# A change to a kernel

A Trainium2 kernel in Tile for eight cores. Each change is traced through the code before it is run; then its result is given, and at the end why.

## The inputs

From the reference program:

~~~python
kernel_name = 'mk_seq_postln_d1_jaxref_r8_3d908b'
~~~

The reference program's inputs, by name, type and shape, before any split over the cores:

~~~text
L0_attn_x: bfloat16 [4, 1024, 128]
L0_attn_ln_w: bfloat16 [128]
L0_attn_ln_b: bfloat16 [128]
L0_attn_W_in: bfloat16 [128, 512]
L0_attn_conv_w: bfloat16 [256, 1, 4]
L0_attn_conv_b: bfloat16 [256]
L0_attn_W_xproj: bfloat16 [256, 136]
L0_attn_W_dt: bfloat16 [8, 256]
L0_attn_b_dt: bfloat16 [256]
L0_attn_A_log: bfloat16 [256, 64]
L0_attn_D: bfloat16 [256]
L0_attn_W_out: bfloat16 [256, 128]
L0_ffn_router_w: bfloat16 [4, 128, 4]
L0_ffn_router_b: bfloat16 [4, 4]
L0_ffn_ln_g: bfloat16 [4, 4, 128]
L0_ffn_ln_b: bfloat16 [4, 4, 128]
L0_ffn_w1: bfloat16 [4, 4, 128, 512]
L0_ffn_b1: bfloat16 [4, 4, 512]
L0_ffn_w2: bfloat16 [4, 4, 512, 128]
L0_ffn_b2: bfloat16 [4, 4, 128]
~~~

## The kernel

This version passes the check below.

~~~python
from contextlib import ExitStack
import concourse.bass as bass
import concourse.tile as tile
from concourse import mybir
from concourse.replica_groups import get_cc_xor_peer_info
DT = mybir.dt
F32, BF = DT.float32, DT.bfloat16
ALU = mybir.AluOpType
AF = mybir.ActivationFunctionType
AX = mybir.AxisListType
PSUM = bass.MemoryType.PSUM
T = 1024
NW = 34
TP = 1056
EPS = 1e-5
P8 = ("core_a", "core_b")
L0 = "L0_attn_"
LF = "L0_ffn_"
def input_shard_spec():
    return {
        L0 + "x": (P8, None, None),
        L0 + "W_dt": (None, "hbm"),
        L0 + "b_dt": ("hbm",),
        L0 + "A_log": ("hbm", None),
        L0 + "D": ("hbm",),
        L0 + "W_out": ("hbm", None),
    }
def _bc(ap, dim, n):
    a = [list(d) for d in ap.ap]
    a.insert(dim, [0, n])
    return bass.AP(ap.tensor, ap.offset, a)
def _ap(ap, dims):
    return bass.AP(ap.tensor, ap.offset, [list(ap.ap[0])] + [list(d) for d in dims])
def newton(V, pool, dst, var, n):
    a = pool.tile([128, n], F32, name="nw_a")
    b = pool.tile([128, n], F32, name="nw_b")
    y = pool.tile([128, n], F32, name="nw_y")
    V.tensor_scalar(a[:], var, EPS, None, op0=ALU.add)
    V.tensor_single_scalar(b[:].bitcast(DT.int32), a[:].bitcast(DT.int32), 1, op=ALU.arith_shift_right)
    V.tensor_scalar(y[:].bitcast(DT.int32), b[:].bitcast(DT.int32), -1.0, float(0x5F3759DF), op0=ALU.mult, op1=ALU.add)
    for k in range(3):
        V.tensor_tensor(b[:], y[:], y[:], ALU.mult)
        V.scalar_tensor_tensor(b[:], b[:], -0.5, a[:], op0=ALU.mult, op1=ALU.mult)
        V.scalar_tensor_tensor(dst[:] if k == 2 else y[:], b[:], 1.5, y[:], op0=ALU.add, op1=ALU.mult)
def kernel(tc, ins, outs):
    nc = tc.nc
    out = outs[0]
    i = {k[len(L0):] if k.startswith(L0) else k[len(LF):]: v for k, v in ins.items() if k.startswith(L0)}
    f = {k[len(LF):]: v for k, v in ins.items() if k.startswith(LF)}
    V, S, G, PE, SY = nc.vector, nc.scalar, nc.gpsimd, nc.tensor, nc.sync
    with ExitStack() as es:
        cst = es.enter_context(tc.tile_pool(name="cst", bufs=1))
        big = es.enter_context(tc.tile_pool(name="big", bufs=1))
        wk = es.enter_context(tc.tile_pool(name="wk", bufs=2))
        pid = nc.partition_id()
        h = pid % 2
        man = ExitStack()
        man.enter_context(tc.manual_schedule(engines={mybir.EngineType.PE, mybir.EngineType.Activation,
                                                      mybir.EngineType.DVE, mybir.EngineType.Pool}))
        x_sb = big.tile([128, 8, 128], BF, name="x_sb")
        xv = i["x"][0].rearrange("(t p) m -> p t m", p=128)
        wxi = big.tile([128, 2, 128], BF, name="wxi")
        wz = big.tile([128, 128], BF, name="wz")
        cw = big.tile([128, 2, 512], BF, name="cw")
        wx = big.tile([128, 2, 136], BF, name="wx")
        wdt = cst.tile([8, 128], BF, name="wdt")
        pp = cst.tile([128, 6], BF, name="pp")
        wout = big.tile([128, 128], BF, name="wout")
        alog = big.tile([128, 64], BF, name="alog")
        Win = i["W_in"]
        cwf = i["conv_w"].rearrange("d o k -> o (d k)")
        def col(eng, k, src):
            eng.dma_start(out=pp[:, k : k + 1], in_=src.rearrange("(d o) -> d o", o=1))
        offs = [h * 128, (1 - h) * 128]
        NL = "natural_log_exp_and_others"
        S.preload_act_table_set(NL)
        SY.dma_start(out=x_sb[:, 0:2], in_=xv[:, 0:2])
        SY.dma_start(out=cw[:, 0, :], in_=cwf[:, bass.ds(offs[0] * 4, 512)].broadcast_to([128, 512]))
        SY.dma_start(out=wxi[:, 0, :], in_=Win[:, bass.ds(offs[0], 128)])
        col(S, 0, i["ln_w"])
        col(S, 1, i["ln_b"])
        SY.dma_start(out=cw[:, 1, :], in_=cwf[:, bass.ds(offs[1] * 4, 512)].broadcast_to([128, 512]))
        SY.dma_start(out=wxi[:, 1, :], in_=Win[:, bass.ds(offs[1], 128)])
        col(SY, 4, i["conv_b"][bass.ds(offs[0], 128)])
        SY.dma_start(out=alog[:], in_=i["A_log"][:, :])
        col(SY, 5, i["conv_b"][bass.ds(offs[1], 128)])
        SY.dma_start(out=wx[:, 0, :], in_=i["W_xproj"][bass.ds(offs[0], 128), :])
        SY.dma_start(out=wx[:, 1, :], in_=i["W_xproj"][bass.ds(offs[1], 128), :])
        SY.dma_start(out=wdt[:], in_=i["W_dt"][:, :])
        col(SY, 2, i["b_dt"])
        SY.dma_start(out=x_sb[:, 2:8], in_=xv[:, 2:8])
        SY.dma_start(out=wz[:], in_=Win[:, bass.ds(h * 128 + 256, 128)])
        col(SY, 3, i["D"])
        SY.dma_start(out=wout[:], in_=i["W_out"][:, :])
        ones = cst.tile([128, 128], BF, name="ones")
        V.memset(ones[:], 1.0)
        ident = cst.tile([128, 128], BF, name="ident")
        G.affine_select(out=ident[:], in_=ones[:], pattern=[[-1, 128]], base=0, channel_multiplier=1,
                        compare_op=ALU.is_equal, fill=0.0)
        ec = cst.tile([128, 2], F32, name="ec")
        V.memset(ec[:], -0.5)
        epst = cst.tile([128, 1], F32, name="epst")
        V.memset(epst[:], EPS)
        u = big.tile([128, 2, TP], BF, name="u")
        sz = big.tile([128, T], BF, name="sz")
        dl = big.tile([128, TP], BF, name="dl")
        dtu = big.tile([128, TP], BF, name="dtu")
        Cb = big.tile([128, TP, 2], BF, name="Cb")
        yg1 = big.tile([128, TP], BF, name="yg1")
        xnT = big.tile([128, 3 + T], BF, name="xnT")
        V.memset(xnT[:, 0:3], 0.0)
        V.memset(u[:, :, T:], 0.0)
        V.memset(dl[:, T:], 0.0)
        V.memset(dtu[:, T:], 0.0)
        mj = cst.tile([128, 8], F32, name="mj")
        V.reduce_sum(mj[:], ident[:].rearrange("p (g a) -> p a g", a=8), axis=AX.X)
        mg = cst.tile([128, 8], F32, name="mg")
        V.reduce_sum(mg[:], ident[:].rearrange("p (d g a) -> p g d a", d=2, g=8), axis=AX.XY)
        mdh = cst.tile([128, 2], F32, name="mdh")
        V.reduce_sum(mdh[:], ident[:].rearrange("p (d a) -> p d a", d=2), axis=AX.X)
        i64 = cst.tile([128, 64], F32, name="i64")
        V.reduce_sum(i64[:], ident[:].rearrange("p (d r) -> p r d", d=2), axis=AX.X)
        ei = cst.tile([128, 64], F32, name="ei")
        V.memset(ei[:, 32:33], 0.0)
        V.tensor_copy(ei[:, 0:32], i64[:, 0:32])
        V.tensor_copy(ei[:, 33:64], i64[:, 32:63])
        mwq = cst.tile([128, 4], F32, name="mwq")
        V.reduce_sum(mwq[:], ei[:].rearrange("p (w t) -> p w t", t=16), axis=AX.X)
        mtf = cst.tile([128, 16], F32, name="mtf")
        V.reduce_sum(mtf[:], ei[:].rearrange("p (w t) -> p t w", t=16), axis=AX.X)
        mt = cst.tile([128, 16], BF, name="mt")
        V.tensor_copy(mt[:], mtf[:])
        ms1 = cst.tile([128, 1], F32, name="ms1")
        V.tensor_scalar(ms1[:], i64[:, 0:1], -1.0, 1.0, op0=ALU.mult, op1=ALU.add)
        mB0 = cst.tile([128, 4, 2], BF, name="mB0")
        mB1 = cst.tile([128, 4, 2], BF, name="mB1")
        xo = big.tile([128, 4, 128], BF, name="xo")
        snd = big.tile([128, 4, 128], BF, name="snd")
        rcv = big.tile([128, 4, 128], BF, name="rcv")
        res = big.tile([128, 4, 128], BF, name="res")
        every = big.tile([128, 8, 4, 128], BF, name="every")
        dA = [big.tile([128, 2, 64, 32], F32, name=f"dA{k}") for k in range(2)]
        for k in range(2):
            G.memset(dA[k][:, :, :, 0:1], 0.0)
        G.memset(every[:], 0.0)
        ps = es.enter_context(tc.tile_pool(name="ps", bufs=1, space=PSUM))
        st = big.tile([128, 8, 6], F32, name="st")
        mv = big.tile([128, 8, 2], F32, name="mv")
        rstd = big.tile([128, 8], F32, name="rstd")
        def ln_stats(t0, t1, act):
            for t in range(t0, t1):
                V.bn_stats(st[:, t, :], x_sb[:, t, :])
            for t in range(t0, t1):
                V.bn_aggr(mv[:, t, :], st[:, t, :])
            if not act:
                newton(V, wk, rstd[:, t0:t1], mv[:, t0:t1, 1], t1 - t0)
                return
            S.activation(rstd[:, t0:t1], mv[:, t0:t1, 1], AF.Ln, bias=epst[:, 0:1])
            S.activation(rstd[:, t0:t1], rstd[:, t0:t1], AF.Exp, scale=-0.5)
        def ln_apply(t0, t1, tag):
            pt = ps.tile([128, 128 * (t1 - t0)], BF, name="pt", tag=tag)
            for t in range(t0, t1):
                xh = wk.tile([128, 128], BF, name="xh", bufs=4)
                V.tensor_scalar(xh[:], x_sb[:, t, :], mv[:, t, 0:1], rstd[:, t : t + 1], op0=ALU.subtract, op1=ALU.mult)
                PE.transpose(pt[:, (t - t0) * 128 : (t - t0) * 128 + 128], xh[:], ident[:])
            V.tensor_scalar(xnT[:, 3 + t0 * 128 : 3 + t1 * 128], pt[:], ppf[:, 0:1], ppf[:, 1:2], op0=ALU.mult, op1=ALU.add)
        wck = big.tile([128, 2, 4, 128], BF, name="wck")
        def fold(eng, q):
            eng.tensor_tensor(wck[:, q], _bc(wxi[:, q, :], 1, 4), cw[:, q, :].rearrange("p (d k) -> p k d", k=4), ALU.mult)
        def conv(cs, q, tag):
            n = cs.stop - cs.start
            pc = ps.tile([128, n], F32, name="pc", tag=tag, bufs=2 if tag == "d" else 1)
            for k in range(4):
                PE.matmul(pc[:], wck[:, q, k, :], xnT[:, cs.start + k : cs.stop + k], start=k == 0, stop=k == 3)
            return S.activation(u[:, q, cs], pc[:], AF.Silu, bias=ppf[:, 4 + q : 5 + q])
        def gatez(cs, tag):
            pz = ps.tile([128, cs.stop - cs.start], F32, name="pz", tag=tag, bufs=2 if tag == "d" else 1)
            PE.matmul(pz[:], wz[:], xnT[:, 3 + cs.start : 3 + cs.stop], start=True, stop=True)
            S.activation(sz[:, cs], pz[:], AF.Silu)
        def delta(cs, E, tags, between=None):
            n = cs.stop - cs.start
            pr = ps.tile([8, n], F32, name="pr", tag=tags[0])
            for q in range(2):
                PE.matmul(pr[:], wx[:, q, 0:8], u[:, q, cs], start=q == 0, stop=q == 1)
            dr = wk.tile([8, n], BF, name="dr")
            if E is V:
                V.tensor_copy(dr[:], pr[:])
            else:
                S.copy(dr[:], pr[:])
            pd = ps.tile([128, n], F32, name="pd", tag=tags[1])
            PE.matmul(pd[:], wdt[:], dr[:], start=True, stop=True)
            if between:
                between()
            xx = wk.tile([128, n], F32, name="xx")
            ab = wk.tile([128, n], F32, name="ab")
            S.activation(ab[:], pd[:], AF.Abs, bias=ppf[:, 2:3])
            if E is V:
                V.tensor_scalar(xx[:], pd[:], ppf[:, 2:3], 0.0, op0=ALU.add, op1=ALU.max)
            else:
                S.activation(xx[:], pd[:], AF.Relu, bias=ppf[:, 2:3])
            S.activation(ab[:], ab[:], AF.Exp, scale=-1.0)
            S.activation(ab[:], ab[:], AF.Ln, bias=1.0)
            E.tensor_tensor(dl[:, cs], xx[:], ab[:], ALU.add)
            E.tensor_tensor(dtu[:, cs], dl[:, cs], u[:, 0, cs], ALU.mult)
        def cproj(cs, tag):
            pC = ps.tile([128, cs.stop - cs.start], F32, name="pC", tag=tag)
            for q in range(2):
                PE.matmul(pC[:], wcx[:, q, :], u[:, q, cs], start=q == 0, stop=q == 1)
            for d in range(2):
                S.copy(Cb[d * 64 : d * 64 + 64, cs, d], pC[d * 64 : d * 64 + 64, :])
        c0 = slice(0, 256)
        ln_stats(0, 2, True)
        nA = big.tile([128, 64], F32, name="nA")
        S.activation(nA[:], alog[:], AF.Exp)
        S.preload_act_table(AF.Silu)
        fold(V, 0)
        ppf = cst.tile([128, 6], F32, name="ppf")
        V.tensor_copy(ppf[:, 0:2], pp[:, 0:2])
        ln_apply(0, 2, "u0")
        fold(V, 1)
        V.tensor_copy(ppf[:, 4:6], pp[:, 4:6])
        Aw = big.tile([128, 8, 128], BF, name="Aw")
        Ad = big.tile([128, 2, 64], BF, name="Ad")
        for d in range(2):
            G.tensor_scalar(Ad[:, d, :], nA[:], mdh[:, d : d + 1], -1.0, op0=ALU.mult, op1=ALU.mult)
        for g in range(8):
            G.tensor_scalar(Aw[:, g, :], Ad[:].rearrange("p d n -> p (d n)"), mg[:, g : g + 1], None, op0=ALU.mult)
        conv(c0, 0, "d")
        first_silu = conv(c0, 1, "d")
        S.preload_act_table_set(NL)
        mjb = cst.tile([128, 8, 62], BF, name="mjb")
        V.tensor_copy(mjb[:], _bc(mj[:], 2, 62))
        V.tensor_tensor(mB0[:], _bc(mwq[:], 2, 2), _bc(mdh[:], 1, 4), ALU.mult)
        V.tensor_copy(ppf[:, 2:3], pp[:, 2:3])
        V.tensor_scalar(mB1[:], mB0[:], ms1[:], None, op0=ALU.mult)
        delta(c0, V, ("m", "u0"), lambda: ln_stats(2, 8, False))
        wcx = big.tile([128, 2, 128], BF, name="wcx")
        Dd = cst.tile([128, 2, 2, 64], BF, name="Dd")
        w1p = big.tile([128, 16, 512], BF, name="w1p")
        w2 = big.tile([128, 16, 4, 128], BF, name="w2")
        lgr = big.tile([32, 128], BF, name="lgr")
        b1r = big.tile([128, 512], BF, name="b1r")
        b2r = big.tile([128, 512], BF, name="b2r")
        rw = big.tile([128, 4, 4], BF, name="rw")
        rwf = big.tile([128, 4, 4], F32, name="rwf")
        rb = big.tile([1, 16], BF, name="rb")
        rbf = big.tile([1, 16], F32, name="rbf")
        onef = big.tile([1, 128], F32, name="onef")
        G.memset(onef[:], 1.0)
        lgf = big.tile([128, 2, 16], F32, name="lgf")
        tri = big.tile([128, 4, 4], F32, name="tri")
        identf = cst.tile([128, 128], F32, name="identf")
        id2 = cst.tile([128, 128], BF, name="id2")
        def bd_rows(cp):
            t0 = 62 * cp
            pb = ps.tile([128, 128], F32, name="pb", tag="m", bufs=1)
            for d in range(2):
                for q in range(2):
                    PE.matmul(pb[d * 64 : d * 64 + 64, 0:64], u[:, q, t0 : t0 + 64], wx[:, q, 8:72], start=q == 0, stop=q == 1)
            for d in range(2):
                PE.matmul(pb[d * 64 : d * 64 + 64, 64:128], dtu[:, t0 : t0 + 64], ident[:, d * 64 : d * 64 + 64], start=True, stop=True)
            bd = wk.tile([128, 128], BF, name="bd")
            S.copy(bd[:], pb[:])
            return bd
        def spread_delta(cp, E):
            t0 = 62 * cp
            dB = wk.tile([128, 8, 62], BF, name="dB")
            E.tensor_tensor(dB[:], _bc(dl[:, t0 + 1 : t0 + 63], 1, 8), mjb[:], ALU.mult)
            return dB
        def spread_bd(cp, bd, E1, E2):
            lB = wk.tile([128, 4, 2, 64], BF, name="lB", bufs=3)
            mB = mB0 if cp == 0 else mB1
            E1.tensor_tensor(lB[:].rearrange("p a b n -> p (a b) n"), _bc(bd[:, 0:64], 1, 8),
                             _bc(mB[:].rearrange("p a b -> p (a b)"), 2, 64), ALU.mult)
            rD = wk.tile([128, 64, 16], BF, name="rD", bufs=3)
            E2.tensor_tensor(rD[:], _bc(bd[:, 64:128], 2, 16), _bc(mt[:], 1, 64), ALU.mult)
            return lB, rD
        def decay(cp, g, dB):
            pa = ps.tile([128, 8, 64], F32, name="pa", tag="d", bufs=2)
            PE.matmul(pa[:, :, 0:62], Aw[:, g, :], dB[:], start=True, stop=True)
            return S.activation(dA[cp % 2][:, :, g * 8 : g * 8 + 8, 1:32].rearrange("p w j s -> p j w s"),
                         pa[:, :, 0:62].rearrange("p j (w s) -> p j w s", w=2), AF.Exp)
        NC = 17
        dBs, LR = {}, {}
        dBs[0] = spread_delta(0, V)
        bd0 = bd_rows(0)
        LR[0] = spread_bd(0, bd0, V, V)
        dBs[1] = spread_delta(1, V)
        for g in range(4):
            decay(0, g, dBs[0])
        bd1 = bd_rows(1)
        LR[1] = spread_bd(1, bd1, G, G)
        G.memset(rcv[:], 0.0)
        G.memset(Cb[0:64, :, 1:2], 0.0)
        G.memset(Cb[64:128, :, 0:1], 0.0)
        for q in range(2):
            G.tensor_copy(wcx[:, q].rearrange("p (d n) -> p d n", d=2), _bc(wx[:, q, 72:136], 1, 2))
        G.tensor_copy(ppf[:, 3:4], pp[:, 3:4])
        for d in range(2):
            for w in range(2):
                G.tensor_scalar(Dd[:, d, w, :], i64[:], ppf[:, 3:4], mdh[:, d : d + 1], op0=ALU.mult, op1=ALU.mult)
        late = []
        late.append(SY.dma_start(out=xo[:], in_=i["x"][0].rearrange("(t r p) m -> p t r m", p=128, r=2)[:, :, bass.ds(h, 1), :].rearrange("p t r m -> p t (r m)")))
        G.memset(b1r[:], 0.0)
        G.memset(b2r[:], 0.0)
        late.append(SY.dma_start(out=lgr[0:16], in_=f["ln_g"].rearrange("l e h -> (l e) h")))
        late.append(SY.dma_start(out=lgr[16:32], in_=f["ln_b"].rearrange("l e h -> (l e) h")))
        late.append(SY.dma_start(out=b1r[0:16], in_=f["b1"].rearrange("l e f -> (l e) f")))
        late.append(SY.dma_start(out=b2r[0:4], in_=f["b2"].rearrange("l e h -> l (e h)")))
        late.append(SY.dma_start(out=rw[:], in_=f["router_w"].rearrange("l h e -> h l e")))
        late.append(SY.dma_start(out=rb[:], in_=f["router_b"].rearrange("(o l) e -> o (l e)", o=1)))
        w1t = []
        for le in range(16):
            t = wk.tile([128, 512], BF, name="w1t", bufs=4)
            late.append(SY.dma_start(out=t[:], in_=f["w1"][le // 4, le % 4]))
            w1t.append(t)
            late.append(SY.dma_start(out=w2[:, le], in_=f["w2"][le // 4, le % 4].rearrange("(c f) h -> f c h", c=4)))
        for dm in late:
            tc.add_manual_dep(dm.ins, first_silu.ins.name, mybir.DependencyInfo(mybir.DependencyClass.Sync, mybir.DependencyReason.DATA), reason="late load")
        coll = es.enter_context(tc.collective(replica_groups=[list(range(8))], shared_outs=[rcv[:], every[:]], sems=8))
        def moe_consts():
            G.tensor_scalar(b1r[:], b1r[:], 1.0 / 128, None, op0=ALU.mult)
            G.tensor_copy(rwf[:], rw[:])
            G.tensor_copy(identf[:], ident[:])
            G.tensor_scalar(id2[:], ident[:], 2.0, None, op0=ALU.mult)
            G.memset(tri[:], 0.0)
            for e in range(1, 4):
                G.memset(tri[:, e, 0:e], 1e-30)
            G.tensor_copy(rbf[:], rb[:])
            pg = ps.tile([128, 32], BF, name="pg", tag="m")
            PE.transpose(pg[:], lgr[:], ident[0:32, 0:32])
            S.copy(lgf[:].rearrange("p a b -> p (a b)"), pg[:])
            G.tensor_tensor(lgf[:, 1], lgf[:, 1], lgf[:, 0], ALU.subtract)
            G.tensor_scalar(lgf[:, 1], lgf[:, 1], 1.0 / 128, None, op0=ALU.mult)
        lws = {}
        def moe_lw(le):
            lw = wk.tile([128, 128], BF, name="lw")
            G.tensor_scalar(lw[:], ident[:], lgf[:, 0, le : le + 1], lgf[:, 1, le : le + 1], op0=ALU.mult, op1=ALU.add)
            lws[le] = lw
        def moe_prep(le):
            pw = ps.tile([128, 512], F32, name="pw", tag="m")
            PE.matmul(pw[:], lws[le][:], w1t[le][:], start=True, stop=False)
            PE.matmul(pw[:], _ap(ident[:, le : le + 1], [(0, 128)]), b1r[:], start=False, stop=True)
            S.copy(w1p[:, le], pw[:])
        own = big.tile([128, 4, 128], F32, name="own")
        ygs = {}
        def gate(t, E):
            cs = slice(t * 256, t * 256 + 256)
            yg = wk.tile([128, 2, 128], BF, name="yg")
            E.tensor_tensor(yg[:].rearrange("p r m -> p (r m)"), yg1[:, cs], sz[:, cs], ALU.mult)
            ygs[t] = yg
        def send(t):
            yg = ygs[t]
            pq = ps.tile([128, 2, 128], F32, name="pq", tag="m")
            PE.matmul(pq[:, 0, :], yg[:, bass.ds(1 - h, 1), :].rearrange("p r m -> p (r m)"), wout[:], start=True, stop=True)
            PE.matmul(pq[:, 1, :], yg[:, bass.ds(h, 1), :].rearrange("p r m -> p (r m)"), wout[:], start=True, stop=False)
            PE.matmul(pq[:, 1, :], id2[:], xo[:, t, :], start=False, stop=True)
            S.copy(snd[:, t, :], pq[:, 0, :])
            S.copy(own[:, t, :], pq[:, 1, :])
            for arm in tc.SwitchCoreId([mybir.EngineType.Pool]):
                peer = get_cc_xor_peer_info(arm.logical, 1, node_id_4=arm.node_id_4)
                coll.remote_dma(rcv[:, t, :], snd[:, t, :], remote_sem=coll.sems[t], pid=peer.peer_pid,
                                routing_id=peer.peer_routing_id, dma_engine_mask=peer.peer_dma_mask)
                coll.wait_inc(coll.sems[t], bin(peer.peer_dma_mask).count("1"), acquire=[rcv[:, t, :]])
        x1 = big.tile([128, 4, 128], F32, name="x1")
        s6 = big.tile([128, 4, 6], F32, name="s6")
        m2 = big.tile([128, 4, 2], F32, name="m2")
        rs = big.tile([128, 4], F32, name="rs")
        ra = big.tile([128, 4, 128], F32, name="ra")
        def norm1(t, E):
            E.tensor_tensor(ra[:, t, :], own[:, t, :], rcv[:, t, :], ALU.add)
        def norm2(t):
            V.bn_stats(s6[:, t, :], ra[:, t, :])
            V.bn_aggr(m2[:, t, :], s6[:, t, :])
        def norm3(t, E):
            S.activation(rs[:, t : t + 1], m2[:, t, 1:2], AF.Ln, bias=epst[:, 0:1])
            S.activation(rs[:, t : t + 1], rs[:, t : t + 1], AF.Exp, scale=-0.5)
            E.tensor_scalar(x1[:, t, :], ra[:, t, :], m2[:, t, 0:1], rs[:, t : t + 1], op0=ALU.subtract, op1=ALU.mult)
        units = [(cp, w, jh) for cp in range(NC) for w in range(2 if cp < NC - 1 else 1) for jh in range(2)]
        hts, pus = {}, {}
        def drive(k):
            cp, w, jh = units[k]
            lB, rD = LR[cp]
            first = cp == 0 and w == 0
            pu = ps.tile([128, 32, 32], F32, name="pu", tag=f"u{jh}", bufs=1)
            for b in range(2):
                j0 = jh * 32 + b * 16
                for q in range(2):
                    PE.matmul(pu[:, b * 16 : b * 16 + 16, q * 16 : q * 16 + 16],
                              lB[:, w * 2 + q].rearrange("p d n -> p (d n)"), rD[:, j0 : j0 + 16, :],
                              start=q == 0, stop=q == 1 and first)
            if not first:
                for b in range(2):
                    j0 = jh * 32 + b * 16
                    src = hts[cp][:, 0, j0 : j0 + 16, 31] if w else hts[cp - 1][:, 1, j0 : j0 + 16, 31]
                    PE.matmul(pu[:, b * 16 : b * 16 + 16, 0], ident[:], src, start=False, stop=True)
            pus[k] = pu
        def scan(k):
            cp, w, jh = units[k]
            V.tensor_tensor_scan(hts[cp][:, w, jh * 32 : jh * 32 + 32, :].rearrange("p j s -> p (j s)"),
                                 dA[cp % 2][:, w, jh * 32 : jh * 32 + 32, :].rearrange("p j s -> p (j s)"),
                                 pus[k][:].rearrange("p j s -> p (j s)"), 0.0, ALU.mult, ALU.add)
        ENDS = (3, 4, 8, 12, 15, 16)
        pys = {"p": None, "p0": 0}
        def contract(cp, s0, s1):
            nw = 2 if cp < NC - 1 else 1
            t0 = 62 * cp
            ht = hts[cp]
            if pys["p"] is None:
                pys["p"] = ps.tile([128, 4, 32, 2, 2], F32, name="py", tag="y", bufs=1)
                pys["p0"] = cp
                npair = min(e for e in ENDS if e >= cp) - cp + 1
                for w in range(nw):
                    for d in range(2):
                        PE.matmul(pys["p"][0 : 64 * nw, 0:npair, :, w, d], Dd[:, d, 0:nw, :].rearrange("p w j -> p (w j)"),
                                  _ap(u[:, 0, 62 * cp + 31 * w :], [(62, npair), (1, 32)]), start=w == 0 and d == 0, stop=False)
            py = pys["p"]
            for s in range(s0, s1):
                PE.matmul(py[0 : 64 * nw, cp - pys["p0"], s, 0:nw], _ap(ht[:, 0, 0, s:], [(32, 64 * nw)]),
                          _ap(Cb[:, t0 + s :, :], [(62, nw), (1, 2)]), start=False, stop=s == 31 and cp in ENDS)
        def evict(cp):
            nw = 2 if cp < NC - 1 else 1
            py, p0 = pys["p"], pys["p0"]
            npair = cp - p0 + 1
            tb = 62 * p0
            for w in range(nw):
                for d in range(2):
                    S.copy(_ap(yg1[d * 64 : d * 64 + 64, tb + 31 * w :], [(62, npair), (1, 32)]),
                           py[w * 64 : w * 64 + 64, 0:npair, :, w, d])
            pys["p"] = None
        c1, c2 = slice(256, 512), slice(512, 1024)
        def rest(part):
            if part == 0:
                S.preload_act_table(AF.Silu)
                for c in (c1, c2):
                    for q in range(2):
                        conv(c, q, "d")
            elif part == 1:
                gatez(slice(0, 512), "d")
                gatez(slice(512, 1024), "d")
                S.preload_act_table_set(NL)
                delta(c1, G, ("m", "y"))
                delta(c2, G, ("m", "y"))
            else:
                for c in (slice(0, 512), c2):
                    cproj(c, "y")
        hts[0] = wk.tile([128, 2, 64, 32], BF, name="ht", bufs=3)
        drive(0)
        for g in range(4, 8):
            decay(0, g, dBs[0])
        ln_apply(2, 8, "y")
        todo = {}
        preps = 0
        for k, (cp, w, jh) in enumerate(units):
            slot = k % 4
            if slot == 0 and cp + 1 < NC:
                hts[cp + 1] = wk.tile([128, 2, 64, 32], BF, name="ht", bufs=3)
            if k + 1 < len(units):
                drive(k + 1)
            scan(k)
            if cp == 0:
                if slot < 2:
                    for g in range(slot * 4, slot * 4 + 4):
                        decay(1, g, dBs[1])
                else:
                    rest(slot - 2)
                if slot == 1:
                    bd = bd_rows(2)
                    dBs[2] = spread_delta(2, G)
                    LR[2] = spread_bd(2, bd, G, G)
            else:
                if cp == 1 and slot == 0:
                    rest(2)
                if cp + 1 < NC:
                    for g in (slot * 2, slot * 2 + 1):
                        last_exp = decay(cp + 1, g, dBs[cp + 1])
                n = 8 if cp < NC - 1 else 16
                contract(cp - 1, slot * n, slot * n + n)
                if slot == 1 and cp + 2 < NC:
                    bd = bd_rows(cp + 2)
                    dBs[cp + 2] = spread_delta(cp + 2, G)
                    LR[cp + 2] = spread_bd(cp + 2, bd, G, G)
                if slot == 2 and cp == 1:
                    moe_consts()
                    moe_lw(0)
                elif slot % 2 == 0 and 2 <= cp and preps < 16:
                    moe_prep(preps)
                    preps += 1
                    if preps < 16:
                        moe_lw(preps)
            for fn in todo.pop(k, []):
                fn()
            if cp >= 1 and k % 4 == (3 if cp < NC - 1 else 1) and cp - 1 in ENDS:
                evict(cp - 1)
                t = {4: 0, 8: 1, 12: 2}.get(cp - 1)
                if t is not None:
                    todo.setdefault(k + 1, []).append(lambda t=t: gate(t, G))
                    todo.setdefault(k + 2, []).append(lambda t=t: send(t))
                    todo.setdefault(k + 4, []).append(lambda t=t: norm1(t, G))
                    todo.setdefault(k + 7, []).append(lambda t=t: norm2(t))
                    todo.setdefault(k + 8, []).append(lambda t=t: norm3(t, G))
        for k in sorted(todo):
            for fn in todo[k]:
                fn()
        contract(NC - 1, 0, 32)
        evict(NC - 1)
        gate(3, V)
        send(3)
        man.close()
        ms = es.enter_context(tc.tile_pool(name="ms", bufs=2))
        o = out.rearrange("b (t r p) m -> p t r b m", r=2, p=128)
        def rsqrt(n, m):
            r = ms.tile([128, n], F32, name=f"r{n}", bufs=4)
            G.tensor_scalar(r[:], m[:, :, 1], EPS, None, op0=ALU.add)
            G.tensor_tensor(r[:], r[:], ec[:, 0:n], ALU.pow)
            return r
        def stats(src):
            n = src.shape[1]
            s = ms.tile([128, n, 6], F32, name=f"s{n}", bufs=4)
            m = ms.tile([128, n, 2], F32, name=f"m{n}", bufs=4)
            for t in range(n):
                V.bn_stats(s[:, t, :], src[:, t, :])
            for t in range(n):
                V.bn_aggr(m[:, t, :], s[:, t, :])
            return m, rsqrt(n, m)
        def norm(dst, src, m, r):
            for t in range(src.shape[1]):
                V.tensor_scalar(dst[:, t, :], src[:, t, :], m[:, t, 0:1], r[:, t : t + 1], op0=ALU.subtract, op1=ALU.mult)
        def route(l, x):
            n = x.shape[1]
            pf = ps.tile([128, n * 128], F32, name="pf", tag="m")
            for t in range(n):
                PE.transpose(pf[:, t * 128 : t * 128 + 128], x[:, t, :], identf[:])
            xf = ms.tile([128, n * 128], F32, name=f"xf{n}")
            S.copy(xf[:], pf[:])
            pl = ps.tile([128, n, 4], F32, name="pl", tag="m")
            for t in range(n):
                PE.matmul(pl[:, t, :], xf[:, t * 128 : t * 128 + 128], rwf[:, l, :], start=True, stop=False)
                PE.matmul(pl[:, t, :], onef[:], rbf[:, l * 4 : l * 4 + 4], start=False, stop=True)
            lo = ms.tile([128, n, 4], F32, name=f"lo{n}")
            V.tensor_copy(lo[:], pl[:])
            gt = ms.tile([128, n, 4, 4], F32, name=f"gt{n}")
            V.tensor_tensor(gt[:], _bc(lo[:], 3, 4), _bc(lo[:], 2, 4), ALU.subtract)
            V.tensor_tensor(gt[:], gt[:], _bc(tri[:], 1, n), ALU.is_lt)
            rk = ms.tile([128, n, 4], F32, name=f"rk{n}")
            V.reduce_sum(rk[:], gt[:], axis=AX.X)
            q0 = ms.tile([128, n, 4], F32, name=f"q0{n}")
            q1 = ms.tile([128, n, 4], F32, name=f"q1{n}")
            df = ms.tile([128, n, 4], F32, name=f"df{n}")
            G.tensor_scalar(q0[:], rk[:], 0.0, 0.5, op0=ALU.is_equal, op1=ALU.mult)
            G.tensor_scalar(q1[:], rk[:], 1.0, 0.5, op0=ALU.is_equal, op1=ALU.mult)
            G.tensor_tensor(df[:], q0[:], q1[:], ALU.subtract)
            G.tensor_tensor(q0[:], q0[:], q1[:], ALU.add)
            G.tensor_tensor(lo[:], lo[:], df[:], ALU.mult)
            th = ms.tile([128, n], F32, name=f"th{n}")
            cm = ms.tile([128, n, 4], F32, name=f"cm{n}")
            V.reduce_sum(th[:], lo[:], axis=AX.X)
            S.activation(th[:], th[:], AF.Tanh)
            G.tensor_tensor(df[:], df[:], _bc(th[:], 2, 4), ALU.mult)
            G.tensor_tensor(cm[:], df[:], q0[:], ALU.add)
            return cm
        def layer(l, x, first=None):
            n = x.shape[1]
            m, r = stats(x)
            xh = ms.tile([128, n, 128], BF, name=f"xhm{n}")
            norm(xh, x, m, r)
            pt = ps.tile([128, n * 128], BF, name="ptm", tag="y")
            for t in range(n):
                PE.transpose(pt[:, t * 128 : t * 128 + 128], xh[:, t, :], ident[:])
            xT = ms.tile([128, n * 128], BF, name=f"xT{n}")
            V.tensor_scalar(xT[:], pt[:], 1.0, None, op0=ALU.add)
            N = n * 128
            hh = ms.tile([128, 16, N], BF, name=f"hh{n}", bufs=2)
            per = 1024 // N
            for k in range(16 // per):
                ph = ps.tile([128, per, N], F32, name="ph", tag=f"u{k % 2}")
                for c in range(per):
                    fc = k * per + c
                    PE.matmul(ph[:, c, :], w1p[:, l * 4 + fc // 4, (fc % 4) * 128 : (fc % 4) * 128 + 128], xT[:], start=True, stop=True)
                a = S.activation(hh[:, k * per : k * per + per, :], ph[:], AF.Gelu)
                if first is not None:
                    tc.add_manual_dep(a.ins, first.ins.name, mybir.DependencyInfo(mybir.DependencyClass.NoSync, mybir.DependencyReason.DATA), reason="table order")
            cm = route(l, x)
            xn = ms.tile([128, n, 128], F32, name=f"xn{n}", bufs=4)
            for t in range(n):
                py2 = ps.tile([128, 512], F32, name="py2", tag="d", bufs=2)
                PE.matmul(py2[:], _ap(ident[:, l : l + 1], [(0, 128)]), b2r[:], start=True, stop=False)
                for e in range(4):
                    for c in range(4):
                        PE.matmul(py2[:, e * 128 : e * 128 + 128], hh[:, e * 4 + c, t * 128 : t * 128 + 128],
                                  w2[:, l * 4 + e, c, :], start=False, stop=e == 3 and c == 3)
                for e in range(4):
                    V.scalar_tensor_tensor(xn[:, t, :], py2[:, e * 128 : e * 128 + 128], cm[:, t, e : e + 1],
                                           x[:, t, :] if e == 0 else xn[:, t, :], op0=ALU.mult, op1=ALU.add)
            return xn
        GROUPS = [(0, 2), (2, 4)]
        norm1(3, V)
        norm2(3)
        r3 = rsqrt(1, m2[:, 3:4, :])
        V.tensor_scalar(x1[:, 3, :], ra[:, 3, :], m2[:, 3, 0:1], r3[:], op0=ALU.subtract, op1=ALU.mult)
        xs = [x1[:, a:b, :] for a, b in GROUPS]
        for l in range(4):
            for g in range(len(GROUPS)):
                xs[g] = layer(l, xs[g], last_exp if l == 0 else None)
        for g, (a, b) in enumerate(GROUPS):
            gs = slice(a, b)
            n = b - a
            fin = ms.tile([128, n, 128], F32, name="fin")
            V.tensor_tensor(fin[:], xs[g][:], x1[:, gs, :], ALU.add)
            m, r = stats(fin)
            norm(res[:, gs, :], fin, m, r)
            for arm in tc.SwitchCoreId([mybir.EngineType.Pool]):
                rank = arm.logical % 8
                if rank:
                    peer = get_cc_xor_peer_info(arm.logical, rank, node_id_4=arm.node_id_4)
                    coll.remote_dma(every[:, rank, gs, :], res[:, gs, :], remote_sem=coll.sems[4 + g], pid=peer.peer_pid,
                                    routing_id=peer.peer_routing_id, dma_engine_mask=peer.peer_dma_mask)
                else:
                    inc = sum(bin(get_cc_xor_peer_info(arm.logical ^ k, k, node_id_4=arm.node_id_4).peer_dma_mask).count("1") for k in range(1, 8))
                    coll.wait_inc(coll.sems[4 + g], inc, acquire=[every[:, :, gs, :]])
            SY.dma_start(out=o[:, gs, 0, 0, :], in_=res[:, gs, :])
            ev = every[:].rearrange("p (b r) t m -> p b r t m", r=2)
            for t in range(a, b):
                SY.dma_start(out=o[:, t, 1, :, :], in_=ev[:, :, 1, t, :])
                S.dma_start(out=o[:, t, 0, 1:, :], in_=ev[:, 1:, 0, t, :])
~~~

## The check

Each version is built for the chip and then run in the instruction-level simulator with its race detector on. The run must end, and the outputs must be finite and agree with the reference within bounds. A version can fail by a data race, a semaphore race, a deadlock, NaN or inf, wrong values, a read of memory that it has not written, or a refusal by the build. The simulator fills memory that was never written with NaN and refuses most reads of bytes that still belong to an earlier tile. Tile gives a tile its slot at its first write; tiles of one tag take their slots in the order in which the code first writes them, while other ready work may be reordered; a deadlock over slots is found when the kernel is built. The race detector takes semaphore waits and drains, with what follows from them, as order. Queue order serves between TensorE's matmuls and transposes, except in the row-tile case below; on another engine it does not order a compute instruction's write after an earlier compute instruction's read, whatever the distance. It also counts as data races, when nothing orders them, two engines on one PSUM bank and 32-partition quadrant, reads included; two matmuls from different row tiles of one tiling mode into one bank and quadrant; and two Pool instructions in which different Q7 cores both read or both write the same 16 partitions, the cores being counted from each operand's start partition. A wait on an engine's compute instruction covers its earlier compute instructions. Most reads of SBUF or PSUM bytes last written under another tensor's name are refused, padding included.

## Change 1, to the kernel above

~~~diff
--- before.py
+++ after.py
@@ -510,14 +510,14 @@
         ms = es.enter_context(tc.tile_pool(name="ms", bufs=2))
         o = out.rearrange("b (t r p) m -> p t r b m", r=2, p=128)
         def rsqrt(n, m):
-            r = ms.tile([128, n], F32, name=f"r{n}", bufs=4)
+            r = ms.tile([128, n], F32, name=f"r{n}", bufs=8)
             G.tensor_scalar(r[:], m[:, :, 1], EPS, None, op0=ALU.add)
             G.tensor_tensor(r[:], r[:], ec[:, 0:n], ALU.pow)
             return r
         def stats(src):
             n = src.shape[1]
-            s = ms.tile([128, n, 6], F32, name=f"s{n}", bufs=4)
-            m = ms.tile([128, n, 2], F32, name=f"m{n}", bufs=4)
+            s = ms.tile([128, n, 6], F32, name=f"s{n}", bufs=8)
+            m = ms.tile([128, n, 2], F32, name=f"m{n}", bufs=8)
             for t in range(n):
                 V.bn_stats(s[:, t, :], src[:, t, :])
             for t in range(n):
@@ -581,7 +581,7 @@
                 if first is not None:
                     tc.add_manual_dep(a.ins, first.ins.name, mybir.DependencyInfo(mybir.DependencyClass.NoSync, mybir.DependencyReason.DATA), reason="table order")
             cm = route(l, x)
-            xn = ms.tile([128, n, 128], F32, name=f"xn{n}", bufs=4)
+            xn = ms.tile([128, n, 128], F32, name=f"xn{n}", bufs=8)
             for t in range(n):
                 py2 = ps.tile([128, 512], F32, name="py2", tag="d", bufs=2)
                 PE.matmul(py2[:], _ap(ident[:, l : l + 1], [(0, 128)]), b2r[:], start=True, stop=False)
@@ -593,7 +593,7 @@
                     V.scalar_tensor_tensor(xn[:, t, :], py2[:, e * 128 : e * 128 + 128], cm[:, t, e : e + 1],
                                            x[:, t, :] if e == 0 else xn[:, t, :], op0=ALU.mult, op1=ALU.add)
             return xn
-        GROUPS = [(0, 2), (2, 4)]
+        GROUPS = [(0, 1), (1, 2), (2, 3), (3, 4)]
         norm1(3, V)
         norm2(3)
         r3 = rsqrt(1, m2[:, 3:4, :])
~~~

### Trace

1. The diff, hunk by hunk.
 - `rsqrt`: `r{n}` goes from 4 to 8 slots.
 - `stats`: `s{n}` and `m{n}` go from 4 to 8 slots.
 - `layer`: `xn{n}` goes from 4 to 8 slots.
 - `GROUPS`: two groups of n=2 become four of n=1. This reaches every `...{n}` tile, `fin`, `per`, the PSUM tags m, y, u0, u1 and d, `coll.sems[4 + g]`, and the `gs` slices of `res`, `every` and `o`.

2. Is there a semaphore for every group? `sems=8` gives indices 0 to 7. `send(t)` uses 0, 1, 2 and 3. The last loop uses `coll.sems[4 + g]`: g=0 gives 4, g=1 gives 5, g=2 gives 6 and g=3 gives 7. None is shared and none is out of range.

3. Does each wait still match its increments? Every rank from 1 to 7 makes one `remote_dma` per group, and core 0 waits for the sum of the seven mask counts, formed with the same xor arguments. That count does not contain n. Groups 0 and 3 wait on separate semaphores, so an increment of one cannot satisfy the other.

4. Can the four waits on core 0 deadlock? While core 0's Pool sits in the wait for group 0, the peers must finish group 0. They need core 0's `send(0)` to `send(3)`, which are traced before `man.close()`. Nothing the peers send depends on core 0's later routing or `rsqrt` work, so there is no cycle.

5. Shapes at n=1. N=128 and `per = 1024 // N` = 8, so k runs over 0 and 1.
 - `ph` is [128,8,128] fp32, 4096 bytes, two banks, the size of `pu` under u0 and u1.
 - At k=0, c=0..7 gives fc 0..7; at k=1, fc 8..15. The weights are `w1p[:, l*4 + fc//4]`, columns `(fc % 4)*128`. All 16 chunks are covered once.
 - Each output is 512 bytes, four to a bank, so none crosses a bank.

6. Four `start=True` matmuls now share a bank, where there were two. Does a later one spoil an earlier one? The Trainium skill's PSUM page says the first-matmul flag clears bits, not data. Each of these is a single matmul with `stop=True`, so the cleared bits are never used for a later addition. The Gelu then reads finished data.

7. PSUM room: u0 2 banks, u1 2, y 1, d 2, m 1, total 8. `pf` shrinks to 512 bytes, `ptm` to 256, and `py2` stays one bank. No tag grows.

8. `py2` at t=0: one bias matmul with `start=True` over 512 columns, then 16 accumulating matmuls into four 128-column ranges. `hh[:, e*4+c, 0:128]` fits `hh1`. The sums per token are the same as before.

9. Slots of `xn1`. Layer 0 writes four tiles, layer 1 four more. The ninth, layer 2 group 0, needs the slot of layer 0 group 0, whose last read is layer 1 group 0 (`x[:, t, :] if e == 0`), earlier in code. The last four are read by `fin`. All waits point backwards.

10. Slots of `r1`. The first tile is `r3`, then 16 from layers and 4 from the end: 21 through 8 slots. `r3` waits for `rcv[:, 3, :]`, so group 0's `r1` may be delayed behind it. `r3` needs nothing from a layer, so this costs time only. `s1`, `m1` (20 each), `fin` (4 through 2) and `hh1` (16 through 2) are each last read before their reuse in code.

11. SBUF space: `hh` falls from 2×8192 to 2×4096 bytes; `xn` is 4×1024 against 8×512, unchanged. Other n=2 scratch halves. The total drops.

12. Operands at n=1: `ec[:, 0:1]`, `m[:, :, 1]` as [128,1], `_bc(th[:], 2, 4)` as [128,1,4], and `_bc(tri[:], 1, 1)` as [128,1,4,4] against `gt1`. `res[:, gs, :]`, `o[:, gs, 0, 0, :]` and `every[:, rank, gs, :]` select equal sizes. All scratch is written whole before being read.

13. Table order: `first` is passed for all four groups at l=0, so each Gelu of layer 0 still follows `last_exp`. Pool operands all start at partition 0, so Q7 cores keep their own partitions.

14. Are the output reads covered? `every[:, :, gs, :]` is acquired per group, and the output loop reads `t in range(a, b)`, exactly that column. The riskiest new access is group 3's arrival in `every`, closed by `coll.wait_inc(coll.sems[4 + g], inc, ...)` with index 7 inside `sems=8`. No fault was found; a pass is expected.

Verdict before the run: it passes the check (chance of passing: 88 in 100).

### Result

The version passed the check.

## Why change 1 passed

A near version deadlocked:

~~~text
concourse.bass_interp.DeadlockException: Deadlock detected!
Tile py2_7119 (needed by I-7120, InstMatmult from kernel.py::587) is waiting for a slot of tag 'd' of pool 'ps' (bufs=2); all of that tag's slots are held by py2_6949, py2_7034.
Tile xn1_6948 (needed by I-6967, InstTensorScalarPtr from kernel.py::593) is waiting for a slot of tag 'xn1' (without tag= or offset=, a tile's tag is its name) of pool 'ms' (bufs=4); all of that tag's slots are held by xn1_6608, xn1_6693, xn1_6778, xn1_6863.
[cut]
~~~

From that version to this one:

~~~diff
--- before.py
+++ after.py
@@ -511,5 +511,5 @@
         o = out.rearrange("b (t r p) m -> p t r b m", r=2, p=128)
         def rsqrt(n, m):
-            r = ms.tile([128, n], F32, name=f"r{n}", bufs=4)
+            r = ms.tile([128, n], F32, name=f"r{n}", bufs=8)
             G.tensor_scalar(r[:], m[:, :, 1], EPS, None, op0=ALU.add)
             G.tensor_tensor(r[:], r[:], ec[:, 0:n], ALU.pow)
@@ -517,6 +517,6 @@
         def stats(src):
             n = src.shape[1]
-            s = ms.tile([128, n, 6], F32, name=f"s{n}", bufs=4)
-            m = ms.tile([128, n, 2], F32, name=f"m{n}", bufs=4)
+            s = ms.tile([128, n, 6], F32, name=f"s{n}", bufs=8)
+            m = ms.tile([128, n, 2], F32, name=f"m{n}", bufs=8)
             for t in range(n):
                 V.bn_stats(s[:, t, :], src[:, t, :])
@@ -582,5 +582,5 @@
                     tc.add_manual_dep(a.ins, first.ins.name, mybir.DependencyInfo(mybir.DependencyClass.NoSync, mybir.DependencyReason.DATA), reason="table order")
             cm = route(l, x)
-            xn = ms.tile([128, n, 128], F32, name=f"xn{n}", bufs=4)
+            xn = ms.tile([128, n, 128], F32, name=f"xn{n}", bufs=8)
             for t in range(n):
                 py2 = ps.tile([128, 512], F32, name="py2", tag="d", bufs=2)
~~~

The riskiest place is this instruction in `layer`:

~~~python
V.scalar_tensor_tensor(xn[:, t, :], py2[:, e * 128 : e * 128 + 128], cm[:, t, e : e + 1],
                       x[:, t, :] if e == 0 else xn[:, t, :], op0=ALU.mult, op1=ALU.add)
~~~

At e=0 it makes the first write of the new `xn`, and it is the last reader of the old one, `x`. With four groups, layer 0 produces four `xn1` tiles. With four slots, the fifth tile (layer 1, group 0) needs the slot of the first. That slot is freed only after the instruction that is itself waiting for it.

The near version's message shows this: `xn1_6948`, needed by I-6967, waits while `xn1_6608`, `xn1_6693`, `xn1_6778` and `xn1_6863` hold all four slots. The `py2` line is a consequence: tag `d` stays held by tiles whose readers cannot run.

`bufs=8` on `xn` prevents it. The fifth tile takes a free slot, and the ninth (layer 2, group 0) takes that of layer 0, group 0, last read in layer 1. In the starting kernel two groups protected four slots: the fifth tile was layer 2, group 0. The rule comes from the stated slot behaviour (a slot at first write) and the message. The larger `r`, `s` and `m` counts are not shown to be needed; alone they are not run.

The trace in hindsight. Step 9 decided it: the ninth `xn1` reuses a tile last read one layer earlier.

Step 4 is false in "core 0's Pool sits in the wait for group 0": `coll.wait_inc` here only declares a count, and later accesses to the acquired `every` columns wait for it. Also false there is "They need core 0's `send(0)` to `send(3)`": those sends go to the xor-1 peer alone. Its no-deadlock conclusion stands.

Step 11 is false in "Other n=2 scratch halves" for `s`, `m` and `r`: each tile's data halves, but their slots go from 4 to 8.

Step 13's "Pool operands all start at partition 0" fails kernel-wide: `G.memset(Cb[64:128, :, 0:1], 0.0)`; it holds for the n=1 code.

The pass settles slots and space at the build and semaphores in the simulator; the chip is not run.

To carry over. When a change raises the number of groups carried through a layer loop, check that the carried tile's tag has more slots than groups if the first write of the new tile is also the last read of the old one.
